# A change to a kernel

A Trainium2 kernel in raw Bass. Each change is traced through the code before it is run; then its result is given, and at the end why.

## The inputs

From the reference program:

~~~python
kernel_name = 'mk_gps_d1_gnn_r8_5c211b'
~~~

The reference program's inputs, by name, type and shape:

~~~text
x: float32 [6250, 256]
src: int32 [200000]
dst: int32 [200000]
edge_attr_10: float32 [200000, 10]
edge_attr_4: float32 [200000, 4]
node_vec1: float32 [6250, 1]
L0_gnn_W_li0: float32 [64, 64]
L0_gnn_W_li1: float32 [64, 64]
L0_gnn_W_lm0: float32 [64, 64]
L0_gnn_W_lm1: float32 [64, 64]
L0_gnn_W_mlp1: float32 [10, 100]
L0_gnn_W_mlp2: float32 [100, 256]
L0_gnn_W_lo0: float32 [128, 64]
L0_gnn_W_lo1: float32 [128, 64]
L0_mix_Wq: float32 [256, 256]
L0_mix_Wkv: float32 [512, 256]
L0_mix_Wproj: float32 [256, 256]
L0_mix_bproj: float32 [256]
L0_ffn_Wr: float32 [256, 8]
L0_ffn_br: float32 [8]
L0_ffn_ln_g: float32 [8, 256]
L0_ffn_ln_b: float32 [8, 256]
L0_ffn_W1: float32 [8, 256, 1024]
L0_ffn_b1: float32 [8, 1024]
L0_ffn_W2: float32 [8, 1024, 256]
L0_ffn_b2: float32 [8, 256]
~~~

## The kernel

This version passes the check below. Parts that the changes do not touch are left out, as marked.

~~~python
from contextlib import ExitStack
import math
import concourse.bass as bass
from concourse import mybir
P = 128
N_NODES, D, MUL = 6250, 256, 64
NT = -(-N_NODES // P)
N_PAD = NT * P
N_EDGES = 200000
GE, GC = 512, 4
NG = -(-N_EDGES // GE)
NGR = -(-NG // 8) * 8
RING = 8
LATE = 32
# ... lines 15 to 20 stand in the diff
NB = NT
NCH = GC * NG
CQ = -(-NCH // P)
REC = 6
BMAX = P // 2
QUADS = -(-(NCH - (GC - 1) * NB) // GC)
PIECES = NCH + NB - 1 - GC * QUADS
ONES = -(-NB // 4)
TWOS = -(-PIECES // 4) - ONES
NI = QUADS + TWOS + ONES
NPAIR = 2 * QUADS + 2 * TWOS + 2 * ONES
NSEQ = QUADS + 2 * TWOS + 4 * ONES
HID, BAS = 100, 10
HEADS, HD = 8, 32
E, H, TOP = 8, 1024, 2
LO = MUL + E
SB = 256
NSB = (TOP * N_PAD + E * (SB - 1)) // SB
NSOLO = E
NDUO = (NSB - NSOLO) // 2
NBK = NDUO + NSOLO
# ... lines 42 to 44 left out
EPS = 1e-5
C_S, C_X = math.sin(math.pi / 8), math.cos(math.pi / 8)
f32, f32r, bf16, i32 = mybir.dt.float32, mybir.dt.float32r, mybir.dt.bfloat16, mybir.dt.int32
ALU, ACT, AX = mybir.AluOpType, mybir.ActivationFunctionType, mybir.AxisListType
def steps(eng, count, unroll, head, body):
    loops = (count - head) // unroll
    for n in range(head):
        body(n, n % unroll)
    if loops:
        with eng.Fori(0, loops) as i:
            for j in range(unroll):
                body(i * unroll + (head + j), (head + j) % unroll)
    for n in range(head + loops * unroll, count):
        body(n, n % unroll)
# ... lines 59 to 72 left out
def wait_apart(eng, passed, *waits):
    for sem, v in waits:
        eng.wait_ge(sem, v)
# ... lines 76 to 80 left out
class Mem:
    def __init__(self, nc, ctx, prefix):
        self.nc, self.ctx, self.prefix = nc, ctx, prefix
    def sb(self, name, shape, dt=f32):
        return self.ctx.enter_context(self.nc.sbuf_tensor(f"{self.prefix}_{name}", shape, dt))
    def ps(self, name, banks=1):
        return self.ctx.enter_context(self.nc.psum_tensor(f"{self.prefix}_ps_{name}", [P, 512 * banks], f32))
    def sem(self, name):
        return self.nc.alloc_semaphore(f"{self.prefix}_{name}")
def prepare(nc, A, K):
    with ExitStack() as ctx:
        m = Mem(nc, ctx, "prepare")
        w_hi, low_row, w_part = m.sb("w_hi", [3 * BAS, HID], f32r), m.sb("low_row", [3 * BAS, 1]), m.sb("w_part", [3 * BAS, HID])
# ... lines 94 to 100 stand in the diff
        extra, offset, home = (m.sb(z, [P, 1]) for z in ("extra", "offset", "home"))
# ... lines 102 to 119 stand in the diff
                 (K.w_kvT[:, :, 0:2 * D], A["w_kvT"].rearrange("c p n -> p c n")),
                 (K.w_qT[:, :, :], A["w_qT"].rearrange("c p n -> p c n")),
                 (K.w_projT[:, :, :], A["w_projT"].rearrange("c p n -> p c n")),
                 (K.w_e1[:, :], A["w_e1"]), (K.w_e2[:, :], A["w_e2"]),
                 (K.w_lo[:, :, 0:MUL], A["w_lo"]),
                 (K.b_r[:, :], A["b_r"].to_broadcast([P, E])),
                 (K.b_proj[:, :], A["b_proj"].to_broadcast([P, D])),
                 (K.attr[:, :], A["attr"])]
# ... lines 128 to 151 stand in the diff
            g.memset(K.minus_half[:, :], -0.5)
            g.memset(K.eps[:, :], EPS)
            g.memset(K.counts[:, :, 0:1], 0.0)
            g.memset(K.w_e1s[:, :].bitcast(f32), 0.0)
            pool.wait_ge(made, 2)
            g.affine_select(out=low_row[:, :], in_=K.zeros[0:3 * BAS, 0:1], compare_op=ALU.is_gt, fill=-1.0,
                            base=2 * BAS, pattern=[[0, 1]], channel_multiplier=-1)
# ... lines 159 to 162 left out
            g.affine_select(out=K.valid_row[:, :], in_=K.ones[:, 0:NT], compare_op=ALU.is_ge, fill=0.0,
                            base=N_NODES - 1, pattern=[[-P, NT]], channel_multiplier=-1)
# ... lines 165 to 168 left out
            g.affine_select(out=K.head_mask[:, :], in_=K.ones[:, :], compare_op=ALU.is_ge, fill=0.0, base=0,
                            pattern=[[-HD, P // HD], [0, HD]], channel_multiplier=1).then_inc(made, 1)
            pool.wait_ge(made, 3)
            g.affine_select(out=K.head_mask[:, :], in_=K.head_mask[:, :], compare_op=ALU.is_ge, fill=0.0,
                            base=HD - 1, pattern=[[HD, P // HD], [0, HD]], channel_multiplier=-1)
# ... lines 174 to 190 stand in the diff
            def done(ins):
                n[0] += 1
                ins.then_inc(d, 1)
                dve.wait_ge(d, n[0])
            def norms(first, end):
                for t in range(first, end):
# ... lines 197 to 202 stand in the diff
            v.memset(need[:, :], 0.0)
            done(v.tensor_scalar(ends[:, :, :], ends[:, :, :], 7, None, ALU.arith_shift_right))
            done(v.tensor_copy(endf[:, :, :], ends[:, :, :]))
            blocks = row[:, :].unsqueeze(1).to_broadcast([P, CQ, P])
            v.tensor_tensor(under[0][:, :, :], blocks, endf[:, :, 1:2].to_broadcast([P, CQ, P]), ALU.is_gt)
            done(v.tensor_tensor(under[1][:, :, :], blocks, endf[:, :, 0:1].to_broadcast([P, CQ, P]), ALU.is_ge))
            ready_at["chunks"] = n[0]
# ... lines 210 to 216 stand in the diff
            done(v.tensor_tensor(length[:, :], found[:, 1:2], found[:, 0:1], ALU.subtract))
            done(v.tensor_copy(bits[:, 0:1], length[:, :]))
            v.tensor_scalar(bits[:, 1:2], bits[:, 0:1], 2, None, ALU.arith_shift_right)
            v.tensor_scalar(bits[:, 2:3], bits[:, 0:1], 1, 1, ALU.arith_shift_right, ALU.bitwise_and)
# ... lines 221 to 228 left out
            dve.wait_ge(summed, 2)
# ... lines 230 to 237 left out
            v.tensor_scalar(place[:, pairs], entry[:, :], 2.0, offset[:, :], ALU.mult, ALU.add)
            done(v.tensor_scalar(place[:, singles], entry[:, 0:4 * ONES], 0.0, found[:, 1:2], ALU.mult, ALU.add))
            for z, at in ((0, pairs), (1, singles)):
# ... lines 241 to 258 stand in the diff
            ends_A, ends_B = QUADS, QUADS + 2 * TWOS
            done(v.scalar_tensor_tensor(four(begun[0:1, singles]), twice(tab_b[0:1, spare]), 0.0,
# ... lines 261 to 265 left out
            v.tensor_scalar(K.item_base[:, 0:ends_A], tab_b[:, 0:2 * QUADS:2], float(NB), None, ALU.add)
            v.tensor_scalar(K.item_base[:, ends_A:ends_B], tab_b[:, 2 * QUADS:2 * (QUADS + TWOS)], float(NB), None, ALU.add)
            done(v.scalar_tensor_tensor(four(K.item_base[:, ends_B:]), twice(tab_b[:, spare]), float(NB),
# ... lines 269 to 295 stand in the diff
            pe.wait_ge(router_in, 16)
            for h in range(2):
                x = nc.tensor.matmul(p_router[:, 0:E], K.ones[:, :], K.w_r[:, h, :], start=h == 0, stop=h == 1)
            x.then_inc(columns, 1)
# ... lines 300 to 315 stand in the diff
            pe.wait_ge(second_in, 16)
# ... lines 317 to 333 stand in the diff
        m = Mem(nc, ctx, "nodes")
        two = lambda name, shape, dt=f32: [m.sb(f"{name}{k}", shape, dt) for k in range(2)]
        i16 = mybir.dt.int16
# ... lines 337 to 343 stand in the diff
        k_low, q_low, q_high = (two(z, [P, D]) for z in ("k_low", "q_low", "q_high"))
        m_t, b_t, v_t = two("m", [P, D]), two("b", [P, D]), two("v", [P, 2, P + 1])
        ps_T, ps_v, ps_q, sums = (m.ps(z) for z in ("T", "v", "q", "sums"))
        ps_c = sums[:, 0:2 * (P + 1)]
# ... lines 348 to 354 stand in the diff
        warm = m.sb("warm", [P, 1])
        onto_in, onto = (m.sem(z) for z in ("onto_in", "onto"))
        dst_in = [m.sem(f"dst_in{k}") for k in range(RING)]
        el_in, el_out = ([m.sem(f"{z}{k}") for k in range(2)] for z in ("el_in", "el_out"))
        el_all = K.el_d.rearrange("g b z e -> (g b z e)")[0:2 * P * NEL * EC].rearrange("(p n) -> p n", p=P)
        res_out, q_out = ([m.sem(f"{z}{k}") for k in range(2)] for z in ("res_out", "q_out"))
        block = ctx.enter_context(nc.Block())
        static = lambda n: isinstance(n, int)
        old = lambda n: not (static(n) and n < 2)
        one = lambda d, n: d[bass.ds(n, 1), :, :].rearrange("a p d -> (a p) d")
# ... lines 365 to 379 left out
        def _(sp):
            lengths_in = lambda n, k: sp.dma_start(el[k][:, :, :].rearrange("p r e -> p (r e)"), A["el"][:, bass.ds(n * EC, EC)]).then_inc(el_in[k], 16)
            def body(n, k4, early):
                k = k4 % 2
                if not early or static(n) and n >= LATE:
                    sp.wait_ge(c["f"], n + 1)
                    sp.dma_start(one(K.table_d, n), tile(f, n)).then_inc(c["f_out"], 16)
                sp.wait_ge(c["res"], n + 1)
                sp.dma_start(one(K.resid_d, n), res[k][:, :]).then_inc(res_out[k], 16)
                sp.wait_ge(c["q"], n + 1)
                sp.dma_start(one(K.qT_d, n), q_t[k][:, :]).then_inc(q_out[k], 16)
# ... lines 391 to 396 left out
                if static(n) and LATE <= n < LATE + 4:
                    at = slice((n - LATE) * EIGHT, (n - LATE + 1) * EIGHT)
                    sp.wait_ge(c["f_scaled"], n - LATE + 1)
# ... lines 400 to 402 left out
            for dst_w, src_w in ((w_loT, "w_loT"), (w_proj, "w_proj"), (b_rows, "b_rows")):
                sp.dma_start(dst_w[:, :, :], A[src_w]).then_inc(onto_in, 16)
            in_phases(sp, body)
            sp.wait_ge(c["f_out"], 16 * (4 + NT - LATE))
# ... lines 407 to 410 left out
        @block.gpsimd
        def _(pool):
# ... lines 413 to 421 stand in the diff
                g.indirect_dma_start(out=dst[slot][:, :], out_offset=None, in_=A["dst_rows"],
                                     in_offset=bass.IndirectOffsetOnAxis(ap=K.groups_i[:, bass.ds(n, 1)], axis=0),
# ... lines 424 to 430 stand in the diff
                if old(n):
                    pool.wait_ge(res_out[k], per(n, k) - 16)
# ... lines 433 to 441 left out
                g.tensor_tensor(q_t[k][:, :], q_high[k][:, :], q_low[k][:, :], ALU.add).then_inc(c["q"], 1)
                if static(n) and LATE - 4 <= n < LATE:
# ... lines 444 to 457 stand in the diff
                    dve.wait_ge(c["ranked"], n - 3)
                v.tensor_scalar(passed[:, slot % 4, :], dst[slot][:, :].bitcast(i16).rearrange("p (e h) -> p e h", h=2)[:, :, 0],
                                K.node[:, bass.ds(n, 1)], None, ALU.is_le, ALU.add,
# ... lines 461 to 466 stand in the diff
                v.tensor_scalar(k_low[k][:, :], ps_k[k][:, 0:D], 0.0, None, ALU.min).then_inc(c["low"], 1)
                dve.wait_ge(c["m"], n + 1)
# ... lines 469 to 479 left out
                if old(n):
                    dve.wait_ge(c["context"], n - 1)
                v.scalar_tensor_tensor(k_t[k][:, :], ps_k[k][:, 0:D], 0.0, k_low[k][:, :], ALU.max, ALU.add).then_inc(c["k"], 1)
# ... lines 483 to 489 stand in the diff
                        dve.wait_ge(el_out[k], per(n, k) - 16)
                    v.tensor_tensor(el_lo[k], el[k][:, :, :], el_hi[k].bitcast(f32), ALU.subtract).then_inc(c["el_lo"], 1)
                if static(n) and n == LATE - 5:
                    dve.wait_ge(c["deg"], 1)
                    v.tensor_scalar(K.dis[:, :], ps_deg[:, 0:NT], float(GE), None, ALU.mult).then_inc(c["degree"], 1)
                    dve.wait_ge(c["degree"], 1)
                    v.tensor_tensor(K.dis[:, :], ps_deg[:, NT:2 * NT], K.dis[:, :], ALU.add).then_inc(c["degree"], 1)
                    dve.wait_ge(c["degree"], 2)
# ... lines 498 to 504 stand in the diff
                    dve.wait_ge(c["scales"], 1)
                if static(n) and LATE <= n < LATE + 4:
                    at = slice((n - LATE) * EIGHT, (n - LATE + 1) * EIGHT)
                    dve.wait_ge(c["f"], LATE)
# ... lines 509 to 516 left out
            v.tensor_tensor(K.ksum_bd[:, :, :], pc[:, :, P:P + 1].to_broadcast([P, 2, P // HD]),
                            first_of_head.to_broadcast([P, 2, P // HD]), ALU.mult).then_inc(c["built"], 1)
        @block.scalar
        def _(act):
            a = nc.scalar
            def normed(n, k):
                if old(n):
                    act.wait_ge(c["turned"], n - 1)
                a.activation(xn[k][:, :], tile(x, n), ACT.Identity, scale=rstd[:, bass.ds(n, 1)],
                             bias=shift[:, bass.ds(n, 1)]).then_inc(c["xn"], 1)
            def turned(n, k):
                act.wait_ge(c["turned"], n + 1)
                if old(n):
                    act.wait_ge(c["queries"], n - 1)
                a.copy(xnT[k][:, :], ps_T[:, 0:D]).then_inc(c["xnT"], 1)
            def body(n, k4, early):
# ... lines 533 to 540 stand in the diff
                pf = ps_f[k][:, :].rearrange("p (c h n) -> p c h n", c=2, h=2)
                if static(n) and n == LATE:
                    act.wait_ge(c["scales"], 1)
                if early and not (static(n) and n >= LATE):
                    a.copy(tile(f, n).rearrange("p (c n) -> p c n", c=2), pf[:, :, 0, :]).then_inc(c["f"], 1)
                else:
                    a.activation(tile(f, n).rearrange("p (c n) -> p c n", c=2), pf[:, :, 0, :], ACT.Identity,
                                 scale=K.sc_f[:, bass.ds(n, 1)]).then_inc(c["f"], 1)
                if old(n):
                    act.wait_ge(c["b"], n - 1)
                a.activation(m_t[k][:, :].rearrange("p (c n) -> p c n", c=2), pf[:, :, 1, :], ACT.Identity,
                             scale=K.sc_m[:, bass.ds(n, 1)]).then_inc(c["m"], 1)
                act.wait_ge(c["low"], n + 1)
                a.activation(k_low[k][:, :], k_low[k][:, :], ACT.Exp).then_inc(c["k_exp"], 1)
# ... lines 555 to 560 left out
                a.copy(v_t[k][:, :, 0:P], ps_v[:, 0:D].rearrange("p (c n) -> p c n", c=2)).then_inc(c["v"], 1)
                if not (static(n) and n >= NEL):
                    act.wait_ge(el_in[k], per(n, k))
                    if old(n):
                        act.wait_ge(el_out[k], per(n, k) - 16)
# ... lines 566 to 572 stand in the diff
            act.wait_ge(c["ones"], 1)
            in_phases(act, body)
            a.activation(warm[:, :], K.eps[:, :], ACT.Silu)
# ... lines 576 to 582 left out
        def _(pe):
            t = nc.tensor
            def turn(n, k):
                pe.wait_ge(c["xn"], n + 1)
                if not (static(n) and n == 0):
                    pe.wait_ge(c["xnT"], n)
                for h in range(2):
                    z = t.transpose(ps_T[:, h * P:(h + 1) * P], xn[k][:, h * P:(h + 1) * P], K.ident[:, :])
                z.then_inc(c["turned"], 1)
            def degrees():
                pe.wait_ge(c["ranked"], NT)
                counts = ps_deg.rearrange("p (z t) -> p z t", z=2)
                t.matmul(counts, K.step[:, 0, :], K.counts[:, :, 1:], start=True, stop=False)
                t.matmul(counts, K.step[:, 1, :], K.counts[:, :, 0:NT], start=False, stop=True).then_inc(c["deg"], 1)
            def project(n, k):
                pe.wait_ge(c["xnT"], n + 1)
# ... lines 599 to 603 left out
                t.matmul(ps_f[k][:, 256:512], xb, K.w_nodeB[:, :], start=True, stop=True).then_inc(c["fm"], 1)
# ... lines 605 to 607 left out
                t.matmul(ps_k[k][:, 0:D], xb, K.w_kvT[:, 1, 0:D], start=False, stop=True).then_inc(c["keys"], 1)
# ... lines 609 to 611 left out
                t.matmul(ps_v[:, 0:D + 2 * E], xb, K.w_kvT[:, 1, D:], start=False, stop=True).then_inc(c["values"], 1)
# ... lines 613 to 616 left out
                if static(n) and n == LATE - 4:
                    pe.wait_ge(c["degree"], 2)
# ... lines 619 to 623 left out
            def context(n, k):
                pe.wait_ge(c["k"], n + 1)
                pe.wait_ge(c["v"], n + 1)
                first, last = (static(n) and n == e for e in (0, NT - 1))
# ... lines 628 to 641 left out
            pe.wait_ge(c["xnT"], NT)
# ... lines 643 to 655 left out
        self.at, self.order, self.records = at, order, records
# ... lines 657 to 659 left out
def step_list():
# ... lines 661 to 666 left out
    at = {1: 0, 2: QUADS, 4: QUADS + 2 * TWOS}
    order, records, steps = 0, [0] * 4, []
# ... lines 669 to 680 left out
def edges(nc, A, K, acc):
    FREE, AHEAD = 4, 2
    MSG = 2 * D + MUL
    with ExitStack() as ctx:
# ... lines 685 to 691 left out
        warm = m.sb("warm", [P, 1])
# ... lines 693 to 709 left out
        block = ctx.enter_context(nc.Block())
# ... lines 711 to 740 left out
        def _(act):
            def silu(n, k):
                act.wait_ge(c["hidden"], n + 1)
                nc.scalar.activation(hT[k % 2][:, :], ps_h[0:HID, :], ACT.Silu,
                                     scale=1 / math.sqrt(BAS)).then_inc(c["act"], 1)
# ... lines 746 to 762 left out
            act.sem_inc(c["scaled"], FREE)
# ... lines 764 to 874 left out
            pe.sem_inc(c["summed"], AHEAD)
# ... lines 876 to 886 left out
SIZES = [4, 5, 5, 5, 5, 5, 5, 5, 4, 3, 3]
FIRSTS = [sum(SIZES[:b]) for b in range(len(SIZES))]
MOST = max(SIZES)
GM = 1 + TOP * MOST
# ... lines 891 to 894 left out
def update(nc, A, K, acc, out):
    with ExitStack() as ctx:
# ... lines 897 to 905 left out
        stats = K.item_base[:, 0:NT * 6].rearrange("p (t z) -> p t z", z=6)
        pads = K.w_kvT[:, :, :].rearrange("p c n -> p (c n)")[:, 0:4 * D].bitcast(i32).rearrange("p (r w) -> p r w", w=2)
        mean, var, diff = (m.sb(z, [P, NT]) for z in ("mean", "var", "diff"))
# ... lines 909 to 915 left out
        part = [room[:, k * E * GM:(k + 1) * E * GM].rearrange("p (e g) -> p e g", e=E) for k in range(3)]
        hot, place = part[0:2], part[2]
        mask = K.item_base[:, NT * 6:NT * 6 + E * GM].rearrange("p (e g) -> p e g", e=E)
        upto = K.head_mask[:, 0:E * GM].rearrange("p (e g) -> p e g", e=E)
# ... lines 920 to 929 left out
        ranked = lambda b: ps_r[b % 2][:, 0:E * TOP * SIZES[b]].rearrange("p (e g) -> p e g", e=E)
        ps_d, ps_l = m.ps("den"), m.ps("onto_logits")
        grouped = lambda a: a[:, 0:4 * LO].rearrange("p (g n) -> p g n", g=4)
# ... lines 933 to 939 left out
        block = ctx.enter_context(nc.Block())
# ... lines 941 to 1155 left out
            def done(ins):
                n_done[0] += 1
                ins.then_inc(r, 1)
                dve.wait_ge(r, n_done[0])
# ... lines 1160 to 1186 left out
            def moments_of(b):
                at = of(b)
                (m0, s0), (m1, s1) = ((stats[:, at, 3 * h + 1], stats[:, at, 3 * h + 2]) for h in range(2))
                dve.wait_ge(c["stats"], done_at[b])
                v.tensor_tensor(diff[:, at], m0, m1, ALU.subtract)
                v.tensor_tensor(mean[:, at], m0, m1, ALU.add)
                done(v.tensor_tensor(var[:, at], s0, s1, ALU.add))
                done(v.scalar_tensor_tensor(diff[:, at], diff[:, at], 0.25, diff[:, at], ALU.mult, ALU.mult))
                done(v.scalar_tensor_tensor(var[:, at], var[:, at], 1.0 / D, diff[:, at], ALU.mult, ALU.add))
                v.tensor_scalar(power[:, 0, at], var[:, at], EPS, None, ALU.add)
                v.tensor_scalar(power[:, 1, at], var[:, at], 1.0 + EPS, EPS * EPS, ALU.mult, ALU.add).then_inc(c["spread"], 1)
# ... lines 1198 to 1204 left out
                v.scalar_tensor_tensor(tok_shift[:, at], mean[:, at], -0.5, power[:, 1, at], ALU.mult, ALU.mult).then_inc(c["scales"], 1)
# ... lines 1206 to 1321 left out
def expert_weights(nc, K, ctx):
    m = Mem(nc, ctx, "weights")
    room = K.x2[:, :, :].rearrange("p t d -> p (t d)")
    part = lambda z: room[:, z * 2 * H:(z + 1) * 2 * H]
    K.w1 = [part(k).rearrange("p (c n) -> p c n", c=2) for k in range(2)]
    K.w2 = [part(2 + k).rearrange("p (c n) -> p c n", n=D) for k in range(2)]
    K.ec = [m.sb(f"constants{k}", [P, 2 + 2 + H // P + 2]) for k in range(4)]
    K.rec = [m.sb(f"rows{k}", [P, 4, 2], i32) for k in range(4)]
def block_expert(sp, K, n):
    return sp.value_load(K.block_expert[0:1, bass.ds(n, 1)], min_val=0, max_val=E - 1)
def load_weights(sp, A, K, e, k):
    one = lambda a: a[bass.ds(e, 1), :, :].rearrange("a p n -> (a p) n")
# ... lines 1334 to 1338 left out
def expert_steps(eng, first, end, body, before=0, after=0):
# ... lines 1340 to 1354 left out
def experts(nc, A, K, out):
    NJ, DB = H // P, 2 * SB
    with ExitStack() as ctx:
# ... lines 1358 to 1368 left out
        ps_h, ps_y, ps_t = [m.ps(f"h{k}") for k in range(2)], [m.ps(f"y{k}", 2) for k in range(2)], m.ps("turned", 2)
        rows_in = [m.sem(f"rows_in{k}") for k in range(2)]
        c = {x: m.sem(x) for x in ("turned", "x", "x_lo", "first", "gelu", "g_lo", "used", "y", "y_turned", "weighted",
                                   "w_hi", "w_lo", "freed", "sp_passed", "added", "passed")}
        block = ctx.enter_context(nc.Block())
        static = lambda n: isinstance(n, int)
# ... lines 1375 to 1498 left out
        PIECES = [(w1, w1_hi, w1_lo, z) for z in range(2)] + [(w2, w2_hi, w2_lo, z) for z in range(2)]
# ... lines 1500 to 1504 left out
        def _(act):
            a = nc.scalar
            def split(n, k, z):
# ... lines 1508 to 1513 left out
                w, hi, lo, half = PIECES[z]
                a.copy(piece(hi, k, half), piece(w, k, half)).then_inc(c["w_hi"], 1)
            def shift(n, k, duo):
# ... lines 1517 to 1520 left out
                for to in ((x_t, x_hi) if duo else (x_t,)):
                    for h in range(2):
                        x = a.activation(to[k % 2][:, h, 0:tokens(duo)], ps_t[:, h * DB:h * DB + tokens(duo)], ACT.Identity,
                                         scale=ec[k % 4][:, h:h + 1], bias=ec[k % 4][:, 2 + h:3 + h])
                x.then_inc(c["x"], 1)
            def gelu(n, k, duo, j):
# ... lines 1527 to 1529 left out
                for to in ((g, g_hi) if duo else (g,)):
                    x = a.activation(to[j % 4][:, 0:tokens(duo)], ps_h[j % 2][:, 0:tokens(duo)], ACT.Gelu,
                                     bias=ec[k % 4][:, 4 + j:5 + j])
# ... lines 1533 to 1546 left out
        def _(dve):
            v = nc.vector
            def split(n, k, z):
                dve.wait_ge(c["w_hi"], 4 * n + (z + 1))
                w, hi, lo, half = PIECES[z]
                v.tensor_tensor(piece(lo, k, half), piece(w, k, half), piece(hi, k, half).bitcast(f32),
                                ALU.subtract).then_inc(c["w_lo"], 1)
# ... lines 1554 to 1600 left out
def program(nc, A, out):
    with ExitStack() as ctx:
        K = Shared()
        unused = nc.snapshot_sems()
        sb = Mem(nc, ctx, "k").sb
        dram = lambda name, shape: nc.dram_tensor(name, shape, f32, kind="Internal").ap()
        K.table_d, K.resid_d = dram("gather_table", (NT, P, D)), dram("residual", (NT, P, D))
        K.qT_d = dram("queries_T", (NT, P, D))
        K.el_d = dram("el_parts", (NELD, BAS, 2, P))
        K.tok_d = dram("tokens", (NT + NPAD, P, D))
        K.ident, K.ones, K.iota_f, K.before, K.head_mask = (
            sb(x, [P, P]) for x in ("ident", "ones", "iota_f", "before", "head_mask"))
        K.minus_half, K.eps = sb("minus_half", [P, NT]), sb("eps", [P, 1])
        K.zeros = sb("zeros", [P, 512])
        K.x2 = sb("x2", [P, NT, D])
        K.valid_row, K.attr, K.dis, K.sc_f, K.sc_m, K.sc_o = (
            sb(x, [P, NT]) for x in ("valid_row", "attr", "dis", "sc_f", "sc_m", "sc_o"))
        K.w_nodeA, K.w_nodeB = sb("w_nodeA", [P, 256]), sb("w_nodeB", [P, 256])
        K.w_kvT, K.w_qT, K.w_projT = sb("w_kvT", [P, 2, 2 * D + 2 * E]), sb("w_qT", [P, 2, 256]), sb("w_projT", [P, 2, 256])
        K.w_e1, K.w_e2 = sb("w_e1", [3 * BAS, HID]), sb("w_e2", [HID, 256])
        K.w_e1s = sb("w_e1s", [P, P], f32r)
        K.w_lo, K.w_rc, K.w_pr, K.b_pr = sb("w_lo", [P, 4, LO]), sb("w_rc", [P, 2, E]), sb("w_pr", [P, 2, E]), sb("b_pr", [P, E])
        K.z, K.std = sb("z", [P, NT, 2 * E]), sb("std", [P, NT])
        K.w_r, K.b_r, K.b_proj = sb("w_r", [P, 2, E]), sb("b_r", [P, E]), sb("b_proj", [P, D])
        K.item_start, K.item_block = sb("item_start", [1, NSEQ], i32), sb("item_block", [1, NSEQ], i32)
        K.item_base = sb("item_base", [P, NSEQ])
        K.ctx_bd, K.ksum_bd = sb("ctx_bd", [P, 2, P]), sb("ksum_bd", [P, 2, P // HD])
        K.block_expert, K.block_row = sb("block_expert", [1, NBK], i32), sb("block_row", [1, NBK], i32)
        K.slots_d = nc.dram_tensor("slots", (NROW, 2), i32, kind="Internal").ap()
        expert_weights(nc, K, ctx)
        with ExitStack() as early:
            first = Mem(nc, early, "first")
            K.step = first.sb("step", [P, 2, P])
# ... lines 1634 to 1640 stand in the diff
        weights = Mem(nc, ctx, "weights")
        K.first_in, K.second_in = ([weights.sem(f"{z}_in{k}") for k in range(2)] for z in ("first", "second"))
        K.rec_in = [weights.sem(f"rows_in{k}") for k in range(4)]
# ... lines 1644 to 1648 left out
def kernel(x, src, dst, edge_attr_10, edge_attr_4, node_vec1, L0_gnn_W_li0, L0_gnn_W_li1, L0_gnn_W_lm0, L0_gnn_W_lm1,
# ... lines 1650 to 1663 left out
    dst_p = rows(dst, NGP * GE, N_PAD - 1)
# ... lines 1665 to 1674 left out
    arrays = {
        "x": rows(np.asarray(x)[:, perm], N_PAD).reshape(NT, P, D),
        "attr": rows(node_vec1, N_PAD).reshape(NT, P).T,
# ... lines 1678 to 1684 stand in the diff
        "w_nodeB": np.concatenate([diag(L0_gnn_W_li1, L0_gnn_W_li1), diag(L0_gnn_W_lm1, L0_gnn_W_lm1)], 1),
        "w_lo": np.stack([w_lo0, w_lo1, w_lo1, w_lo1], 1),
# ... lines 1687 to 1701 left out
    A = {k[3:]: nc.dram_tensor(k, a.shape, mybir.dt.from_np(a.dtype), kind="ExternalInput").ap()
# ... lines 1703 to 1709 left out
~~~

## The check

Each version is built for the chip and then run in the instruction-level simulator with its race detector on. The run must end, and the outputs must be finite and agree with the reference within bounds. A version can fail by a data race, a semaphore race, a deadlock, NaN or inf, wrong values, a read of memory that it has not written, or a refusal by the build. The simulator fills memory that was never written with NaN and refuses most reads of bytes that still belong to an earlier tile.

## Change 1, to the kernel above

~~~diff
--- before.py
+++ after.py
@@ -15,6 +15,8 @@
 ELR = 3
 NEL = 41
 TC = 7
+HEAD, SECOND, THIRD = 21, 30, 38
+GQ = 4
 EC = ELR * P
 NELD = -(-P * NEL * ELR // 10)
 NGP = 4 * P
@@ -94,7 +96,7 @@
         ends = m.sb("ends", [P, CQ, 2], i32); endf = m.sb("endf", [P, CQ, 2])
         number, row = m.sb("number", [P, 1], i32), m.sb("row", [P, P])
         under = [m.sb(f"under{k}", [P, CQ, P], bf16) for k in range(2)]
-        one = m.sb("one", [P, 1], bf16)
+        one = m.sb("one", [P, P], bf16)
         found, length = m.sb("found", [P, 2]), m.sb("length", [P, 1])
         bits, parts = m.sb("bits", [P, 4], i32), m.sb("parts", [P, 3])
         need, prefix, until = (m.sb(z, [P, 2]) for z in ("need", "prefix", "until"))
@@ -102,18 +104,21 @@
         entry, odd = m.sb("entry", [P, NPAIR]), m.sb("odd", [P, ONES, 2, 2])
         begun, mine, place = (m.sb(z, [P, NPAIR + 4 * ONES]) for z in ("begun", "mine", "place"))
         tab_b, tab_s = m.sb("tab_b", [P, NPAIR + 4 * ONES]), m.sb("tab_s", [1, NPAIR + 4 * ONES])
-        last = m.sb("last", [P, NGR], i32)
-        odd_node, signs = m.sb("odd_node", [P, NT]), m.sb("signs", [P, 7, NGR], bf16)
-        balance = m.sb("balance", [P, NT])
-        totals, p_start, p_block, p_router = m.ps("totals"), m.ps("start", 2), m.ps("block", 2), m.ps("router")
+        LP = NGR // GQ
+        last, last_parts, last_f = m.sb("last", [LP, GQ], i32), m.sb("last_parts", [LP, 2, GQ], i32), m.sb("last_f", [LP, 2, GQ])
+        low_upto = m.sb("low_upto", [LP, GQ, P], bf16)
+        in_tile, below_tile = (m.sb(z, [LP, GQ, NT], bf16) for z in ("in_tile", "below_tile"))
+        blocks_of, warm = m.sb("blocks_of", [P, NPAIR + 4 * ONES], bf16), m.sb("warm", [P, 1])
+        totals, p_start, p_block, p_router, p_groups = (m.ps(z, w) for z, w in (
+            ("totals", 1), ("start", 2), ("block", 2), ("router", 1), ("groups", 1)))
         w_mT = m.sb("w_mT", [P, 2, P])
-        made, scaled, d, summed, numbered, balanced = (m.sem(x) for x in (
-            "made", "scaled", "vector_steps", "summed", "numbered", "balanced"))
-        ends_in, last_in, weights_in, stats_done, iotas = (m.sem(x) for x in (
-            "ends_in", "last_in", "weights_in", "stats_done", "iotas"))
+        made, scaled, d, summed, compared, grouped, tables = (m.sem(x) for x in (
+            "made", "scaled", "vector_steps", "summed", "compared", "grouped", "tables"))
+        ends_in, last_in, weights_in, stats_done, iotas, spread, roots = (m.sem(x) for x in (
+            "ends_in", "last_in", "weights_in", "stats_done", "iotas", "spread", "roots"))
         router_in, second_in, columns, centred, through = (m.sem(x) for x in (
             "router_in", "second_in", "columns", "centred", "through"))
-        x_in = [m.sem(f"x_in{k}") for k in range(NT // TC)]
+        x_in = K.x_in
         ready_at = {}
         block = ctx.enter_context(nc.Block())
         loads = [(K.w_nodeA[:, :], A["w_nodeA"]), (K.w_nodeB[:, :], A["w_nodeB"]),
@@ -128,24 +133,28 @@
         @block.sync
         def _(sp):
             sp.dma_start(ends[:, :, :].rearrange("p g z -> p (g z)"), A["dst_ends"]).then_inc(ends_in, 16)
-            sp.dma_start(last[:, :], A["dst_last"].to_broadcast([P, NGR])).then_inc(last_in, 16)
+            sp.dma_start(last[:, :], A["dst_last"]).then_inc(last_in, 16)
             sp.dma_start(K.w_r[:, :, :], A["w_r"].rearrange("c p n -> p c n")).then_inc(router_in, 16)
-            for h in range(NT // TC):
+            def rows_of(h):
                 sp.dma_start(K.x2[:, h * TC:(h + 1) * TC, :],
                              A["x"][h * TC:(h + 1) * TC].rearrange("t p d -> p t d")).then_inc(x_in[h], 16)
+            for h in range(HEAD // TC):
+                rows_of(h)
             sp.dma_start(w_mT[:, :, :], A["w_mT"]).then_inc(second_in, 16)
             for dst, src in loads:
                 sp.dma_start(dst, src).then_inc(weights_in, 16)
+            for h in range(HEAD // TC, NT // TC):
+                rows_of(h)
             sp.wait_ge(weights_in, 16 * len(loads))
         @block.gpsimd
         def _(pool):
             g = nc.gpsimd
-            g.iota(odd_node[:, :], [[2 * P, NT]], base=1, channel_multiplier=2,
-                   allow_small_or_imprecise_dtypes=True).then_inc(numbered, 1)
             g.iota(number[:, :], [[0, 1]], base=0, channel_multiplier=1)
             g.iota(row[:, :], [[0, 2], [1, BMAX]], base=0, channel_multiplier=0, allow_small_or_imprecise_dtypes=True)
             g.iota(odd[:, :, :, :], [[0, 2 * ONES], [1, 2]], base=0, channel_multiplier=0, allow_small_or_imprecise_dtypes=True)
             g.iota(entry[:, :], [[1, NPAIR]], base=0, channel_multiplier=0,
+                   allow_small_or_imprecise_dtypes=True).then_inc(iotas, 1)
+            g.iota(K.iota_f[:, :], [[1, P]], base=0, channel_multiplier=0,
                    allow_small_or_imprecise_dtypes=True).then_inc(iotas, 1)
             g.memset(K.ones[:, :], 1.0).then_inc(made, 1)
             g.memset(K.zeros[:, :], 0.0).then_inc(made, 1)
@@ -174,17 +183,19 @@
             g.affine_select(out=K.step[:, 0, :], in_=K.step[:, 0, :], compare_op=ALU.not_equal, fill=1.0, base=0,
                             pattern=[[-1, P]], channel_multiplier=1)
             g.iota(K.node[:, :], [[P, NT]], base=0, channel_multiplier=1, allow_small_or_imprecise_dtypes=True)
-            g.iota(K.iota_f[:, :], [[1, P]], base=0, channel_multiplier=0, allow_small_or_imprecise_dtypes=True)
+            pool.wait_ge(K.moments, MOMENT_STEPS)
+            g.tensor_tensor(K.rstd[:, 0:HEAD], K.var[:, 0:HEAD], K.eps[:, :].to_broadcast([P, HEAD]), ALU.add).then_inc(spread, 1)
+            pool.wait_ge(spread, 1)
+            g.tensor_tensor(K.rstd[:, 0:HEAD], K.rstd[:, 0:HEAD], K.minus_half[:, 0:HEAD], ALU.pow).then_inc(roots, 1)
         @block.scalar
         def _(act):
-            act.wait_ge(last_in, 16)
-            act.wait_ge(numbered, 1)
-            def groups_below(n, k):
-                if not (isinstance(n, int) and n < TC):
-                    act.wait_ge(balanced, n - (TC - 1))
-                nc.scalar.activation(signs[:, k, :], last[:, :], ACT.Sign, scale=-2.0, bias=odd_node[:, bass.ds(n, 1)],
-                                     accum_out=balance[:, bass.ds(n, 1)]).then_inc(balanced, 1)
-            steps(act, NT, TC, TC, groups_below)
+            act.wait_ge(made, 1)
+            nc.scalar.activation(warm[:, :], K.ones[:, 0:1], ACT.Exp)
+            act.wait_ge(summed, 3)
+            banks = lambda a: a.rearrange("p (h n) -> p h n", h=2)
+            half = (NPAIR + 4 * ONES) // 2
+            nc.scalar.copy(banks(tab_b[:, :]), banks(p_block[:, :])[:, :, 0:half]).then_inc(tables, 1)
+            nc.scalar.copy(banks(tab_s[:, :]), banks(p_start[0:1, :])[:, :, 0:half]).then_inc(tables, 1)
         @block.vector
         def _(dve):
             v, n = nc.vector, [0]
@@ -197,6 +208,22 @@
                     if t % TC == 0:
                         dve.wait_ge(x_in[t // TC], 16)
                     v.bn_stats(K.stats[:, t, :], K.x2[:, t, :]).then_inc(stats_done, 1)
+            def weights_made():
+                dve.wait_ge(weights_in, 16 * len(loads))
+                nc.vector.tensor_scalar(K.w_lo[MUL:P, 0, 0:MUL], K.w_lo[MUL:P, 0, 0:MUL], 1 / math.sqrt(3.0), None,
+                                        ALU.mult).then_inc(scaled, 1)
+                nc.vector.tensor_copy(w_hi[:, :], K.w_e1[:, :]).then_inc(scaled, 1)
+                dve.wait_ge(scaled, 2)
+                dve.wait_ge(made, 3)
+                nc.vector.scalar_tensor_tensor(w_part[:, :], w_hi[:, :].bitcast(f32), low_row[:, :], K.w_e1[:, :], ALU.mult,
+                                               ALU.add).then_inc(scaled, 1)
+                dve.wait_ge(scaled, 3)
+                nc.vector.tensor_copy(K.w_e1s[0:3 * BAS, 0:HID], w_part[:, :]).then_inc(scaled, 1)
+                nc.vector.tensor_scalar(K.sc_m[:, :], K.attr[:, :], C_S / 8.0, None, ALU.mult)
+                dve.wait_ge(centred, 1)
+                nc.vector.tensor_copy(K.w_kvT[:, :, 2 * D + E:], K.w_rc[:, :, :])
+                dve.wait_ge(through, 1)
+                nc.vector.tensor_copy(K.w_kvT[:, :, 2 * D:2 * D + E], p_router[:, E:3 * E].rearrange("p (c e) -> p c e", c=2))
             dve.wait_ge(ends_in, 16)
             dve.wait_ge(iotas, 1)
             v.memset(one[:, :], 1.0)
@@ -210,7 +237,16 @@
             done(v.tensor_scalar(number[:, :], number[:, :], BMAX - 1, None, ALU.bitwise_and))
             done(v.tensor_copy(home[:, :], number[:, :]))
             done(v.tensor_scalar(home[:, :], home[:, :], -float(NB), None, ALU.add))
-            norms(0, 2)
+            dve.wait_ge(last_in, 16)
+            dve.wait_ge(iotas, 2)
+            v.tensor_scalar(last_parts[:, 0, :], last[:, :], 7, None, ALU.arith_shift_right)
+            done(v.tensor_scalar(last_parts[:, 1, :], last[:, :], P - 1, None, ALU.bitwise_and))
+            done(v.tensor_copy(last_f[:, :, :], last_parts[:, :, :]))
+            upto = lambda w: K.iota_f[0:LP, 0:w].unsqueeze(1).to_broadcast([LP, GQ, w])
+            of_last = lambda z, w: last_f[:, z, :].unsqueeze(2).to_broadcast([LP, GQ, w])
+            v.tensor_tensor(low_upto[:, :, :], upto(P), of_last(1, P), ALU.is_ge)
+            v.tensor_tensor(in_tile[:, :, :], upto(NT), of_last(0, NT), ALU.is_equal)
+            v.tensor_tensor(below_tile[:, :, :], upto(NT), of_last(0, NT), ALU.is_gt).then_inc(compared, 1)
             dve.wait_ge(summed, 1)
             low, high = slice(0, BMAX), slice(BMAX, P)
             done(v.tensor_copy(found[:, :], totals[:, 0:2]))
@@ -241,18 +277,20 @@
                 x = v.scalar_tensor_tensor(mine[:, at], entry[:, 0:at.stop - at.start], until[:, z:z + 1], begun[:, at],
                                            ALU.is_lt, ALU.mult)
             done(x)
-            v.tensor_scalar(begun[:, :], mine[:, :], home[:, :], None, ALU.mult)
+            v.tensor_scalar(blocks_of[:, :], mine[:, :], home[:, :], None, ALU.mult)
             done(v.tensor_tensor(place[:, :], place[:, :], mine[:, :], ALU.mult))
             ready_at["look-up"] = n[0]
             dve.wait_ge(columns, 1)
             v.scalar_tensor_tensor(K.w_rc[:, :, :], p_router[:, 0:E].unsqueeze(1).to_broadcast([P, 2, E]), -1.0 / D,
                                    K.w_r[:, :, :], ALU.mult, ALU.add).then_inc(centred, 1)
-            norms(2, 35)
-            dve.wait_ge(summed, 3)
-            banks = lambda a: a.rearrange("p (h n) -> p h n", h=2)
-            half = (NPAIR + 4 * ONES) // 2
-            v.tensor_copy(banks(tab_s[:, :]), banks(p_start[0:1, :])[:, :, 0:half])
-            done(v.tensor_copy(banks(tab_b[:, :]), banks(p_block[:, :])[:, :, 0:half]))
+            norms(0, HEAD)
+            dve.wait_ge(stats_done, HEAD)
+            moments(dve, v, K, 0, 0, HEAD)
+            dve.wait_ge(grouped, 1)
+            v.tensor_copy(K.counts[:, 0, 1:], p_groups[:, 0:NT])
+            v.tensor_copy(K.groups_i[:, :], p_groups[:, 0:NT])
+            weights_made()
+            dve.wait_ge(tables, 2)
             four = lambda a: a.rearrange("p (n z) -> p n z", z=2)
             twice = lambda a: a.unsqueeze(2).to_broadcast([a.shape[0], 2 * ONES, 2])
             spare = slice(2 * (QUADS + TWOS), NPAIR)
@@ -269,27 +307,8 @@
                                         four(tab_b[:, singles]), ALU.add, ALU.add))
             done(v.tensor_copy(K.item_block[:, :], K.item_base[0:1, :]))
             done(v.tensor_scalar(K.item_base[:, :], K.item_base[:, :], float(P), None, ALU.mult))
-            norms(35, NT)
-            dve.wait_ge(weights_in, 16 * len(loads))
-            nc.vector.tensor_scalar(K.w_lo[MUL:P, 0, 0:MUL], K.w_lo[MUL:P, 0, 0:MUL], 1 / math.sqrt(3.0), None,
-                                    ALU.mult).then_inc(scaled, 1)
-            nc.vector.tensor_copy(w_hi[:, :], K.w_e1[:, :]).then_inc(scaled, 1)
-            dve.wait_ge(scaled, 2)
-            dve.wait_ge(made, 3)
-            nc.vector.scalar_tensor_tensor(w_part[:, :], w_hi[:, :].bitcast(f32), low_row[:, :], K.w_e1[:, :], ALU.mult,
-                                           ALU.add).then_inc(scaled, 1)
-            dve.wait_ge(scaled, 3)
-            nc.vector.tensor_copy(K.w_e1s[0:3 * BAS, 0:HID], w_part[:, :]).then_inc(scaled, 1)
-            nc.vector.tensor_scalar(K.sc_m[:, :], K.attr[:, :], C_S / 8.0, None, ALU.mult)
-            dve.wait_ge(centred, 1)
-            nc.vector.tensor_copy(K.w_kvT[:, :, 2 * D + E:], K.w_rc[:, :, :])
-            dve.wait_ge(through, 1)
-            nc.vector.tensor_copy(K.w_kvT[:, :, 2 * D:2 * D + E], p_router[:, E:3 * E].rearrange("p (c e) -> p c e", c=2))
-            dve.wait_ge(balanced, NT)
-            done(v.tensor_scalar(K.counts[:, 0, 1:], balance[:, :], 0.5, NGR / 2, ALU.mult, ALU.add))
-            done(v.tensor_copy(K.groups_i[:, :], K.counts[:, 0, 1:]))
-            dve.wait_ge(stats_done, NT)
-            moments(dve, v, K.moments, K.stats, K.mean[:, :], K.var[:, :], K.diff[:, :])
+            dve.wait_ge(roots, 1)
+            v.scalar_tensor_tensor(K.shift[:, 0:HEAD], K.mean[:, 0:HEAD], -1.0, K.rstd[:, 0:HEAD], ALU.mult, ALU.mult)
         @block.tensor
         def _(pe):
             pe.wait_ge(made, 3)
@@ -300,16 +319,21 @@
             pe.wait_ge(d, ready_at["chunks"])
             for k in range(2):
                 for q in range(CQ):
-                    x = nc.tensor.matmul(totals[:, k:k + 1], under[k][:, q, :], one[:, :], start=q == 0, stop=q == CQ - 1)
+                    x = nc.tensor.matmul(totals[:, k:k + 1], under[k][:, q, :], one[:, 0:1], start=q == 0, stop=q == CQ - 1)
             x.then_inc(summed, 1)
+            pe.wait_ge(compared, 1)
+            for q in range(GQ):
+                nc.tensor.matmul(p_groups[:, 0:NT], low_upto[:, q, :], in_tile[:, q, :], start=q == 0, stop=False)
+                x = nc.tensor.matmul(p_groups[:, 0:NT], one[0:LP, :], below_tile[:, q, :], start=False, stop=q == GQ - 1)
+            x.then_inc(grouped, 1)
             pe.wait_ge(d, ready_at["needs"])
             nc.tensor.matmul(totals[:, 2:4], K.before[:, :], need[:, :], start=True, stop=True)
             nc.tensor.matmul(totals[:, 4:6], K.ones[:, :], need[:, :], start=True, stop=True).then_inc(summed, 1)
             pe.wait_ge(d, ready_at["look-up"])
             half = (NPAIR + 4 * ONES) // 2
-            for ps, w in ((p_start, place), (p_block, begun)):
+            for ps, ones, w in ((p_block, one, blocks_of), (p_start, K.ones, place)):
                 for h in range(2):
-                    x = nc.tensor.matmul(ps[:, h * 512:h * 512 + half], K.ones[:, :], w[:, h * half:(h + 1) * half],
+                    x = nc.tensor.matmul(ps[:, h * 512:h * 512 + half], ones[:, :], w[:, h * half:(h + 1) * half],
                                          start=True, stop=True)
             x.then_inc(summed, 1)
             pe.wait_ge(centred, 1)
@@ -317,17 +341,18 @@
             for h in range(2):
                 x = nc.tensor.matmul(p_router[:, (1 + h) * E:(2 + h) * E], w_mT[:, h, :], K.w_rc[:, h, :], start=True, stop=True)
             x.then_inc(through, 1)
-def moments(dve, v, stepped, stats, mean, var, diff):
-    (m0, s0), (m1, s1) = ((stats[:, :, 3 * h + 1], stats[:, :, 3 * h + 2]) for h in range(2))
+def moments(dve, v, K, call, first, end):
+    stepped, at, before = K.moments, slice(first, end), call * MOMENT_STEPS
+    mean, var, diff = K.mean[:, at], K.var[:, at], K.diff[:, at]
+    (m0, s0), (m1, s1) = ((K.stats[:, at, 3 * h + 1], K.stats[:, at, 3 * h + 2]) for h in range(2))
     v.tensor_tensor(diff, m0, m1, ALU.subtract).then_inc(stepped, 1)
     v.tensor_tensor(mean, m0, m1, ALU.add).then_inc(stepped, 1)
     v.tensor_tensor(var, s0, s1, ALU.add).then_inc(stepped, 1)
-    dve.wait_ge(stepped, 3)
+    dve.wait_ge(stepped, before + 3)
     v.tensor_scalar(mean, mean, 0.5, None, ALU.mult).then_inc(stepped, 1)
     v.scalar_tensor_tensor(diff, diff, 0.25, diff, ALU.mult, ALU.mult).then_inc(stepped, 1)
-    dve.wait_ge(stepped, 5)
+    dve.wait_ge(stepped, before + 5)
     v.scalar_tensor_tensor(var, var, 1.0 / D, diff, ALU.mult, ALU.add).then_inc(stepped, 1)
-    dve.wait_ge(stepped, MOMENT_STEPS)
 MOMENT_STEPS = 6
 def nodes(nc, A, K):
     with ExitStack() as ctx:
@@ -337,7 +362,7 @@
         dst = [m.sb(f"dst{k}", [P, GE], i32) for k in range(RING)]
         passed = m.sb("passed", [P, 4, GE], bf16)
         x, f = K.x2, m.sb("f", [P, NT, D])
-        rstd, shift = m.sb("rstd", [P, NT]), m.sb("shift", [P, NT])
+        rstd, shift = K.rstd, K.shift
         el, el_parts = two("el", [P, ELR, P]), two("el_parts", [P, ELR, 2, P], f32r)
         el_hi, el_lo = ([z[:, :, i, :] for z in el_parts] for i in range(2))
         xn, xnT, res, k_t, q_t = (two(z, [P, D]) for z in ("xn", "xnT", "res", "k", "q"))
@@ -348,7 +373,7 @@
         ps_f, ps_k = ([m.ps(f"{z}{k}") for k in range(2)] for z in ("f", "k"))
         ps_deg = ps_q[:, D:D + 2 * NT]
         c = {z: m.sem(z) for z in (
-            "ranked", "deg", "degree", "clamped", "dis", "scales", "rstd", "shift", "var", "xn", "turned", "xnT", "fm", "keys",
+            "ranked", "deg", "degree", "clamped", "dis", "scales", "rstd", "shift", "var", "stats", "std", "xn", "turned", "xnT", "fm", "keys",
             "values", "queries", "f", "m", "b", "low", "q_low", "q_parts", "k_exp", "q_exp", "v", "ones", "k", "q", "res", "context",
             "f_scaled", "f_out", "built", "el_hi", "el_lo")}
         w_loT, w_proj, b_rows = m.sb("w_loT", [P, 4, P]), m.sb("w_proj", [P, 2, D]), m.sb("b_rows", [P, 2, P])
@@ -413,9 +438,13 @@
             g = nc.gpsimd
             g.memset(v_t[0][:, :, P:P + 1], 1.0)
             g.memset(v_t[1][:, :, P:P + 1], 1.0).then_inc(c["ones"], 1)
-            g.tensor_tensor(rstd[:, :], K.var[:, :], K.eps[:, :].to_broadcast([P, NT]), ALU.add).then_inc(c["var"], 1)
-            pool.wait_ge(c["var"], 1)
-            g.tensor_tensor(rstd[:, 0:4], rstd[:, 0:4], K.minus_half[:, 0:4], ALU.pow).then_inc(c["rstd"], 1)
+            def roots(call, first, end):
+                pool.wait_ge(K.moments, (call + 1) * MOMENT_STEPS)
+                g.tensor_tensor(rstd[:, first:end], K.var[:, first:end], K.eps[:, :].to_broadcast([P, end - first]),
+                                ALU.add).then_inc(c["var"], 1)
+                pool.wait_ge(c["var"], call)
+                g.tensor_tensor(rstd[:, first:end], rstd[:, first:end], K.minus_half[:, first:end],
+                                ALU.pow).then_inc(c["rstd"], 1)
             def search(n, slot):
                 if not (static(n) and n < RING):
                     pool.wait_ge(c["ranked"], n - (RING - 1))
@@ -424,7 +453,7 @@
                                      bounds_check=NGP - 1, oob_is_err=False).then_inc(dst_in[slot], 16)
             for n in range(4):
                 search(n, n)
-            g.tensor_tensor(rstd[:, 4:NT], rstd[:, 4:NT], K.minus_half[:, 4:NT], ALU.pow).then_inc(c["rstd"], 1)
+            roots(1, HEAD, SECOND)
             def body(n, k4, early):
                 k = k4 % 2
                 pool.wait_ge(c["b"], n + 1)
@@ -444,14 +473,26 @@
                     at = slice((n - LATE + 4) * 13, min((n - LATE + 5) * 13, NT))
                     pool.wait_ge(c["clamped"], 1)
                     g.tensor_tensor(K.dis[:, at], K.dis[:, at], K.minus_half[:, at], ALU.pow).then_inc(c["dis"], 1)
+                if static(n) and n == LATE - 7:
+                    roots(2, SECOND, THIRD)
+                if static(n) and n == LATE - 1:
+                    roots(3, THIRD, NT)
             in_phases(pool, body, rolled=False)
         @block.vector
         def _(dve):
             v = nc.vector
+            def norms(first, end):
+                for t in range(first, end):
+                    dve.wait_ge(K.x_in[t // TC], 16)
+                    v.bn_stats(K.stats[:, t, :], K.x2[:, t, :]).then_inc(c["stats"], 1)
+            def moments_of(call, first, end):
+                dve.wait_ge(c["stats"], end - HEAD)
+                moments(dve, v, K, call, first, end)
             def shifts(part, at):
                 dve.wait_ge(c["rstd"], part)
                 v.scalar_tensor_tensor(shift[:, at], K.mean[:, at], -1.0, rstd[:, at], ALU.mult, ALU.mult).then_inc(c["shift"], 1)
-            shifts(1, slice(0, 4))
+            norms(HEAD, SECOND)
+            moments_of(1, HEAD, SECOND)
             def rank(n, slot):
                 dve.wait_ge(dst_in[slot], per(n, slot, 16, RING))
                 if not (static(n) and n < 4):
@@ -461,6 +502,11 @@
                                 accum_out=K.counts[:, 1, bass.ds(n + 1, 1)]).then_inc(c["ranked"], 1)
             def body(n, k4, early):
                 k = k4 % 2
+                if static(n) and n == LATE - 5:
+                    shifts(2, slice(SECOND, THIRD))
+                if static(n) and n == LATE + 1:
+                    shifts(3, slice(THIRD, NT))
+                    v.scalar_tensor_tensor(K.std[:, :], K.var[:, :], EPS, rstd[:, :], ALU.add, ALU.mult)
                 dve.wait_ge(c["keys"], n + 1)
                 if old(n):
                     dve.wait_ge(c["k"], n - 1)
@@ -483,7 +529,17 @@
                 if early and not (static(n) and 2 * n + 1 >= NT):
                     rank(2 * n + 1, (2 * k4 + 1) % RING)
                 if static(n) and n == 0:
-                    shifts(2, slice(4, NT))
+                    shifts(1, slice(HEAD, SECOND))
+                if static(n) and n in (LATE - 8, LATE - 7):
+                    first = SECOND + 4 * (n - (LATE - 8))
+                    norms(first, first + 4)
+                if static(n) and n == LATE - 7:
+                    moments_of(2, SECOND, THIRD)
+                if static(n) and LATE - 5 <= n < LATE - 1:
+                    first = THIRD + 3 * (n - (LATE - 5))
+                    norms(first, min(first + 3, NT))
+                if static(n) and n == LATE - 2:
+                    moments_of(3, THIRD, NT)
                 if not (static(n) and n >= NEL):
                     dve.wait_ge(c["el_hi"], n + 1)
                     if old(n):
@@ -498,7 +554,6 @@
                     v.tensor_scalar(K.dis[:, :], K.dis[:, :], 1.0, None, ALU.max).then_inc(c["clamped"], 1)
                 if static(n) and n == LATE - 1:
                     dve.wait_ge(c["dis"], 4)
-                    v.scalar_tensor_tensor(K.std[:, :], K.var[:, :], EPS, rstd[:, :], ALU.add, ALU.mult)
                     v.scalar_tensor_tensor(K.sc_f[:, :], K.dis[:, :], 1 / 80.0, K.attr[:, :], ALU.mult, ALU.mult)
                     v.scalar_tensor_tensor(K.sc_o[:, :], K.dis[:, :], C_X / math.sqrt(128.0), K.attr[:, :],
                                            ALU.mult, ALU.mult).then_inc(c["scales"], 1)
@@ -533,8 +588,9 @@
                 k = k4 % 2
                 if not (static(n) and n + 1 >= NT):
                     turned(n + 1, 1 - k)
-                if static(n) and n == 2:
-                    act.wait_ge(c["shift"], 2)
+                for part, first in ((1, 5), (2, SECOND), (3, THIRD)):
+                    if static(n) and n + 2 == first:
+                        act.wait_ge(c["shift"], part)
                 if not (static(n) and n + 2 >= NT):
                     normed(n + 2, k)
                 act.wait_ge(c["fm"], n + 1)
@@ -566,7 +622,6 @@
                     a.copy(el_hi[k], el[k][:, :, :]).then_inc(c["el_hi"], 1)
                 act.wait_ge(c["q_low"], n + 1)
                 a.activation(q_low[k][:, :], q_low[k][:, :], ACT.Exp).then_inc(c["q_exp"], 1)
-            act.wait_ge(c["shift"], 1)
             normed(0, 0)
             normed(1, 1)
             turned(0, 0)
@@ -1634,7 +1689,8 @@
             K.node, K.groups_i, K.counts = first.sb("node", [P, NT]), first.sb("groups_i", [P, NT], i32), first.sb("counts", [P, 2, NT + 1])
             K.stats = first.sb("stats", [P, NT, 6])
             K.mean, K.var, K.diff = (first.sb(z, [P, NT]) for z in ("mean", "var", "diff"))
-            K.moments = first.sem("moments")
+            K.rstd, K.shift = first.sb("rstd", [P, NT]), first.sb("shift", [P, NT])
+            K.moments, K.x_in = first.sem("moments"), [first.sem(f"x_in{k}") for k in range(NT // TC)]
             prepare(nc, A, K)
             nodes(nc, A, K)
         K.settled = nc.allocated_since(unused)
@@ -1678,7 +1734,7 @@
         "edge": np.stack([edge[j:j + NCH] for j in range(GC)], 2).reshape(NCH, P, GC * REC),
         "dst_rows": dst_p.reshape(NGP, GE),
         "dst_ends": ends.reshape(P, CQ * 2),
-        "dst_last": dst_p.reshape(NGP, GE)[:NGR, -1][None],
+        "dst_last": dst_p.reshape(NGP, GE)[:NGR, -1].reshape(NGR // GQ, GQ),
         "el": rows(rows(edge_attr_10, ne).reshape(NCH, P, BAS).transpose(0, 2, 1).reshape(NCH * BAS, P), P * NEL * ELR).reshape(P, NEL * EC),
         "w_e1": np.concatenate([np.repeat(np.asarray(L0_gnn_W_mlp1), 2, 0), np.asarray(L0_gnn_W_mlp1)]), "w_e2": W_2,
         "w_nodeA": np.concatenate([diag(L0_gnn_W_li0, L0_gnn_W_li1), diag(L0_gnn_W_lm0, L0_gnn_W_lm1)], 1),
~~~

### Trace

1. Hunks in order.
- Constants: `HEAD, SECOND, THIRD = 21, 30, 38`, `GQ = 4`.
- prepare's buffers: `one` becomes [P, P] bf16; `last` becomes [LP, 4]; `signs`, `odd_node`, `balance` go; `last_parts`, `last_f`, `low_upto`, `in_tile`, `below_tile`, `blocks_of`, `warm`, PSUM `p_groups` come. Semaphores `compared`, `grouped`, `tables`, `spread`, `roots` come; `x_in` moves to `K`.
- SP: x rows 0..20 load first, the rest after the weights.
- Pool: `iota_f` is made early (`iotas` 2); eps add and power for columns 0..20.
- ACT: the sign counting goes; a warm Exp and two PSUM copies come.
- DVE: comparisons, norms 0..20, `weights_made` earlier, first shift at the end.
- PE: group-count matmuls; block look-up in bf16.
- `moments` takes a slice and a call number.
- nodes: `roots`, `norms`, `moments_of` and `shifts` in three parts; `K.std` at n = 33; ACT waits at n = 3, 28, 36.
- program and inputs: `K.rstd`, `K.shift`, `K.x_in`; `dst_last` reshaped.

2. Is the group count the same number? NG = 391, NGR = 392, LP = 98, so `reshape(NGR // GQ, GQ)` is [98, 4], matching `last`. The old sum gave the number of groups with last <= node. The new one adds `low_upto` (p >= last & 127) times `in_tile` (t == last >> 7), plus ones times `below_tile` (t > last >> 7). That is the same count, at most 392, from 0/1 bf16 operands into fp32. Accumulation starts at `start=q == 0` and all eight matmuls share one bank and one column range. The Trainium skill's PSUM page requires `first_mm` only on the group's first matmul, which holds.

3. Who makes those operands? `K.iota_f` is written by Pool with the second `iotas` increment, and DVE waits `iotas` 2. `last` is waited by `last_in` 16. `last_parts` is written by two instructions, the second under `done`, and the `last_f` copy is also under `done`. `compared` is attached to the third comparison, after the other two on the DVE queue. `one` is written before the chunk steps, which PE waits for by `ready_at["chunks"]`. `one[0:LP, :]` is [98, 128] against [98, 49]; legal, output 128 partitions by 49 columns.

4. Banks: 1 + 2 + 2 + 1 + 1 = 7 of 8. DVE reads `p_groups` after `grouped` 1; ACT reads `p_block` and `p_start` after `summed` 3; PE then writes only `p_router`. These banks differ, so the collision rule does not bite.

5. Does bf16 damage the block table? QUADS = 355, PIECES = 192, ONES = 13, TWOS = 35, NPAIR = 806, half = 429 <= 512. `home` is (number & 63) - 49, in -49..14, which bf16 holds exactly if `mine` is a mask. `mine` is a comparison times `begun`, and `begun`'s own making is left out; the earlier product `mine * home` and `place * mine` use it as a mask. `place` stays fp32 with `K.ones`. `begun` is now not overwritten by the product, but the next printed use writes `begun[0:1, singles]` as output. Closed on the printed lines.

6. `tables`: two increments, both from ACT, after the `tab_b` and `tab_s` copies; DVE waits 2 before reading either. Nothing else writes them. The warm Exp reads `K.ones[:, 0:1]` after `made` 1, the increment on that memset. `warm` is never read.

7. Can prepare deadlock? DVE passes `compared` before waiting `summed` 1; PE waits `compared` only after raising `summed` 1, so neither needs the other in reverse. Pool waits `moments` 6, raised by DVE after `norms(0, 21)`, which needs `x_in[0..2]`. DVE waits `roots` 1 last. Pool raised `made` 3 long before. `weights_made` waits `centred`, raised earlier by DVE itself, and `through`, from PE after look-up. No cycle.

8. Does Pool read `minus_half` and `eps` after they land? Both memsets precede the affine select that raises `made` 3, and Pool waits for `made` 3 before this point. `rstd` is added, waited by `spread`, then powered, and each partition stays with one core. Closed.

9. prepare ends with the `K.shift[:, 0:HEAD]` write carrying no increment, and ACT's `act.wait_ge(c["shift"], 1)` is gone. What orders it before `normed(0, 0)`? The end of the Block. The earlier code leans on the same end: Pool's final `g.iota(K.node...)` carries no increment and DVE reads `K.node` in nodes' `rank`. The mechanism is not printed, so this rests on the Block boundary ordering engine work.

10. x loads may cross that boundary. DVE's nodes `norms` waits `x_in[t // TC]` for every t: 21..27 use index 3, 28..34 index 4, 35..41 index 5, 42..48 index 6. ACT reads tiles >= 21 only after a shift that follows those waits on DVE. Each semaphore gets one DMA and 16. Closed.

11. Counts. Call 1: 9 `stats`, wait 30 - 21 = 9; moments 7..12 with waits 9 and 11; Pool waits 12, `var` 1, `rstd` 1. Call 2: n = 24 norms 30..33, n = 25 norms 34..37, total 17 = 38 - 21; moments reach 18; Pool n = 25 waits 18, `var` 2. Call 3: n = 27..30 start at 38, 41, 44, 47 and end at 49, 11 tiles, total 28 = 49 - 21; moments reach 24; Pool n = 31 waits 24, `var` 3. Mean is the fourth increment of a call and the wait at +5 covers it; var is the sixth and Pool waits for that.

12. Are waits early enough? `shifts(1)` runs in DVE body 0, and ACT waits it at n = 3, before `normed(5)`; tiles 21..29 come far later. `shifts(2)` is at DVE 27, ACT waits at 28 before `normed(30)`. `shifts(3)` is at DVE 33, ACT waits at 36 before `normed(38)`. DVE 33 needs ACT only through body 32, Pool's end of body 31 needs DVE 30's moments, and DVE 31's `dis` wait is met by a Pool instruction ahead of `roots(3)`. No cycle.

13. Are n = 3, 24, 25, 28, 36 Python integers on these engines? `in_phases` is left out. In an early body `rank` is skipped only for static n with 2n + 1 >= 49, so n = 24, if early, must be static on DVE; a head of 4 with unroll 4 fits a loop over 4..23, which agrees with the wait chosen at n = 3. Elements past NEL = 41 need static n as well, and LATE..LATE+3 are static, so 36 in a rolled part would leave at most one trip. Probable, not proved.

14. `K.std` moves from n = 31 to 33, after `rstd` 3, so all its inputs exist. Its readers are not printed; a reader in nodes gated by `scales` would now be early, though none appears in the printed nodes lines.

15. Space: prepare loses 1568 + 5488 + 392 = 7448 bytes and gains about 3.9 KB, so it shrinks; `rstd` and `shift` move from nodes to `first`. Five semaphores replace two in prepare and two join nodes; small.

16. Forecast: every printed count and hand-over closes. The riskiest access is ACT's read of late x, `rstd` and `shift` columns, closed by `act.wait_ge(c["shift"], part)` provided those n are static; unseen phase lines and `K.std` readers leave some doubt. A pass is expected.

Verdict before the run: it passes the check (chance of passing: 80 in 100).

### Result

The version passed the check. It also gave the right result on a Trainium2 chip.

## Why change 1 passed

A near version failed with a data race:

~~~text
PsumBankConflict: PSUM bank conflict (core 0): DVE READ(prepare_ps_router) and the earlier PE WRITE(prepare_ps_router) both use PSUM bank 5, partitions 0-31, and nothing orders them: the earlier instruction is PE instruction #44 and engine DVE is only synchronized with PE instructions through #38.
Prior Instruction I-313 :  PE Matmult out=[dt.float32@prepare_ps_router_set+16:[[512, 128], [1, 8]]] in=[dt.float32@k_w_rc_set+8:[[16, 128], [1, 8]], dt.float32@prepare_w_mT_set+128:[[256, 128], [1, 128]]] start_tensor_calc=True stop_tensor_calc=True tile_size=(128, 128) tile_position=(0, 0)  update:S[prepare_through]++1
[cut]
~~~

From that version to this one:

~~~diff
--- before.py
+++ after.py
@@ -110,5 +110,6 @@
         in_tile, below_tile = (m.sb(z, [LP, GQ, NT], bf16) for z in ("in_tile", "below_tile"))
         blocks_of, warm = m.sb("blocks_of", [P, NPAIR + 4 * ONES], bf16), m.sb("warm", [P, 1])
-        totals, p_start, p_block, p_router = m.ps("totals"), m.ps("start", 2), m.ps("block", 2), m.ps("router")
+        totals, p_start, p_block, p_router, p_groups = (m.ps(z, w) for z, w in (
+            ("totals", 1), ("start", 2), ("block", 2), ("router", 1), ("groups", 1)))
         w_mT = m.sb("w_mT", [P, 2, P])
         made, scaled, d, summed, compared, grouped, tables = (m.sem(x) for x in (
@@ -287,6 +288,6 @@
             moments(dve, v, K, 0, 0, HEAD)
             dve.wait_ge(grouped, 1)
-            v.tensor_copy(K.counts[:, 0, 1:], p_router[:, 64:64 + NT])
-            v.tensor_copy(K.groups_i[:, :], p_router[:, 64:64 + NT])
+            v.tensor_copy(K.counts[:, 0, 1:], p_groups[:, 0:NT])
+            v.tensor_copy(K.groups_i[:, :], p_groups[:, 0:NT])
             weights_made()
             dve.wait_ge(tables, 2)
@@ -323,6 +324,6 @@
             pe.wait_ge(compared, 1)
             for q in range(GQ):
-                nc.tensor.matmul(p_router[:, 64:64 + NT], low_upto[:, q, :], in_tile[:, q, :], start=q == 0, stop=False)
-                x = nc.tensor.matmul(p_router[:, 64:64 + NT], one[0:LP, :], below_tile[:, q, :], start=False, stop=q == GQ - 1)
+                nc.tensor.matmul(p_groups[:, 0:NT], low_upto[:, q, :], in_tile[:, q, :], start=q == 0, stop=False)
+                x = nc.tensor.matmul(p_groups[:, 0:NT], one[0:LP, :], below_tile[:, q, :], start=False, stop=q == GQ - 1)
             x.then_inc(grouped, 1)
             pe.wait_ge(d, ready_at["needs"])
@@ -528,5 +529,5 @@
                 if early and not (static(n) and 2 * n + 1 >= NT):
                     rank(2 * n + 1, (2 * k4 + 1) % RING)
-                if static(n) and n == 2:
+                if static(n) and n == 0:
                     shifts(1, slice(HEAD, SECOND))
                 if static(n) and n in (LATE - 8, LATE - 7):
~~~

The place that could most easily have broken is DVE's read of the group counts out of PSUM while PE goes on issuing. After `dve.wait_ge(grouped, 1)`, DVE copies `p_groups[:, 0:NT]` into `K.counts` and `K.groups_i`. PE does not wait for those copies. It goes on to the `need` sums, the look-up and then, after `centred` and `second_in`, the two `through` matmuls into `p_router`.

Here the counts have their own bank: `("groups", 1)`, the seventh of eight, which PE does not write after `grouped`.

In the near version they sat at `p_router[:, 64:64 + NT]`. The message names a DVE read of `prepare_ps_router` against PE #44, whose update is `prepare_through`. Counting PE matmuls gives 2 + 26 + 8 + 2 = 38 through `summed` 2, then 4 + 2 more make 44. PE #44 waits for `centred`, which orders DVE's earlier `p_router` read before it, and DVE's last `p_router` read follows `dve.wait_ge(through, 1)`, so the reader is a counts copy.

The columns are disjoint (16 to 23 against 64 to 112), but the message applies the rule by bank and partitions. The Trainium skill's PSUM page says the same, by bank and quadrant, even for disjoint columns.

The trace in hindsight. Step 4 decided it, briefly: the banks differ and after `summed` 3 "PE then writes only p_router"; step 7 adds the `through` wait. Neither asks what a shared bank would do, and the closing step ranks the late x columns as riskiest instead.

Step 9 is false in one phrase: "Pool's final `g.iota(K.node...)`" in the earlier code. There `g.iota(K.iota_f...)` came after it; now an add and a power do.

Steps 13 (`in_phases`) and 14 (`K.std` readers) rested on left-out lines, and step 9 on the Block boundary, whose mechanism is not printed. The pass shows that nothing failed there in these runs, without showing the mechanism. The other recounted numbers hold: 7448 bytes lost, about 3.9 KB gained, and 9, 17 and 28 `stats`.

To carry over. When a matmul result moves into PSUM that another engine reads, list every later PE write to that bank and quadrant, disjoint columns included, and find the wait that orders each write with the read, or give the result its own bank.
